# A change to a kernel

A Trainium2 kernel in raw Bass. Each change is traced through the code before it is run; then its result is given, and at the end why.

## The inputs

From the reference program:

~~~python
kernel_name = 'mk_conv_seq_d4_conv_nchw256_r4_f172ab'
~~~

The reference program's inputs, by name, type and shape:

~~~text
x: float32 [8, 64, 16, 16]
L0_conv_Wq: float32 [8, 64]
L0_conv_bq: float32 [8]
L0_conv_Wk: float32 [8, 64]
L0_conv_bk: float32 [8]
L0_conv_Wv: float32 [32, 64]
L0_conv_bv: float32 [32]
L0_conv_Wo: float32 [64, 32]
L0_conv_bo: float32 [64]
L0_conv_gamma: float32 [1]
L1_conv_Wq: float32 [8, 64]
L1_conv_bq: float32 [8]
L1_conv_Wk: float32 [8, 64]
L1_conv_bk: float32 [8]
L1_conv_Wv: float32 [64, 64]
L1_conv_bv: float32 [64]
L2_conv_gamma0: float32 [64]
L2_conv_beta0: float32 [64]
L2_conv_w0: float32 [64, 64, 3, 3]
L2_conv_gamma1: float32 [64]
L2_conv_beta1: float32 [64]
L2_conv_w1: float32 [64, 64, 3, 3]
L3_conv_weight: float32 [4, 4, 16]
L3_conv_bias: float32 [4, 16]
~~~

## The kernel

This version passes the check below.

~~~python
from contextlib import ExitStack
import concourse.bass as bass
import numpy as np
from concourse import mybir
F32 = mybir.dt.float32
F16 = mybir.dt.float16
BF16 = mybir.dt.bfloat16
U32 = mybir.dt.uint32
ALU = mybir.AluOpType
ACT = mybir.ActivationFunctionType
AX = mybir.AxisListType
P = 128
B, C, H, W = 8, 64, 16, 16
G = 2
PAIRS = B // G
N = H * W
CH = N // P
FREE = PAIRS * N
LAYERS = 2
ITERS = LAYERS * PAIRS
CQ = C // 8
CV = C // 2
PARTS = ((0, 0), (0, 1), (1, 0), (1, 1), (0, 2), (2, 0), (1, 2), (2, 1))
SPLIT = 3
DEPTH = 4
TAPS = 9
WP = W + 2
IMG = (H + 2) * WP
HALF = 512
Q = 4
CJ = C // Q
NTOT = B * N
BN_EPS = 1e-5
WARM = (4, 15, 2, 14, 3, 15)
WARM_START = (8, 4, 4, 4)
WARM_ATTENTION = 4
FP16_ROOM = 128.0
(P_BQ0, P_BK0, P_BQ1, P_BK1, P_GAMMA, P_BO, P_BV0, P_BV1, P_BNG0, P_BNB0, P_BNG1, P_BNB1,
 P_BIAS3, P_MQ1, P_MQ2, P_MK1, P_MK2) = range(17)
P_W3 = 17
P_COLS = P_W3 + Q * Q
K_ID = 0
K_MH = K_ID + P
K_FIRST = K_MH + 1
K_AVG = K_FIRST
K_DIF = K_AVG + P
K_REP = K_DIF + P
K_ONES = K_REP + Q * P
K_MASKJ = K_ONES + P
K_MASKF = K_MASKJ + C
K_HOT = K_MASKF + P
K_EPSN = K_HOT + Q
K_COLS = K_EPSN + C + 1
SHIFTS = SPLIT * G * CH
A_Q0, A_K0, A_V0, A_O0, A_Q1, A_K1, A_V1 = (P * n for n in range(7))
A_COLS = 7 * P
def constants():
    part = np.arange(P)
    same_c = part[:, None] % C == part[None, :] % C
    same_g = part[:, None] // C == part[None, :] // C
    k = np.zeros((P, K_COLS), np.float32)
    k[:, K_ID:K_ID + P] = np.eye(P)
    k[:, K_AVG:K_AVG + P] = 0.5 * same_c
    k[:, K_DIF:K_DIF + P] = np.where(same_c, np.where(same_g, 0.5, -0.5), 0)
    for q in range(Q):
        k[:C, K_REP + q * P:K_REP + (q + 1) * P] = (
            (part[:C, None] // CJ == q) & (part[:C, None] % CJ == part[None, :] % CJ))
    k[:, K_ONES:K_ONES + P] = 1.0 / (P * C * TAPS)
    k[:, K_MASKJ:K_MASKJ + C] = part[:, None] % CJ == part[None, :C] % CJ
    k[:, K_MASKF:K_MASKF + P] = same_g & (part[:, None] % CJ == part[None, :] % CJ)
    k[:, K_HOT:K_HOT + Q] = (part[:, None] % C) // CJ == np.arange(Q)
    k[:C, K_EPSN:K_EPSN + C] = BN_EPS * NTOT * np.eye(C)
    k[:, K_MH] = -0.5
    return k
def selectors():
    rows = np.arange(SHIFTS)[:, None, None] % (G * CH)
    return np.broadcast_to(rows == np.arange(G * CH)[None, :, None], (SHIFTS, G * CH, P)).astype(np.float32)
def build(nc, x, attn_w, params, consts, select, conv_w, out):
    with ExitStack() as ctx:
        def sb(name, shape, dt=F32):
            return ctx.enter_context(nc.sbuf_tensor(name, shape, dt))
        def sem(name):
            return ctx.enter_context(nc.semaphore(name))
        xs = [sb(f"x{n}", [P, FREE]) for n in range(LAYERS + 1)]
        aw = sb("aw", [P, A_COLS])
        prm = sb("prm", [P, P_COLS])
        kst = sb("kst", [P, K_COLS])
        sel = sb("sel", [SHIFTS, G * CH, P])
        cw = [sb(f"cw{n}", [P, TAPS, C]) for n in range(2)]
        wv0 = sb("wv0", [P, P])
        const0 = sb("const0", [P, 1])
        proj = sb("proj", [P, 2, 2, N])
        cut1 = sb("cut1", [P, 2, N], BF16)
        rest = sb("rest", [P, 2, N])
        cut2 = sb("cut2", [P, 2, N], BF16)
        qk = sb("qk", [P, DEPTH, 2, N], BF16)
        vt = sb("vt", [P, 2, CH, P])
        negmax = sb("negmax", [P, 2, G * CH])
        junk = sb("junk", [P, G * CH, N], BF16)
        total = sb("total", [P, 2, G * CH])
        lntot = sb("lntot", [P, 2, G * CH])
        shift = sb("shift", [P, G * CH])
        shift_r = sb("shift_r", [P, G * CH])
        shift_p = sb("shift_p", [P, 2, SPLIT, G * CH], BF16)
        shift_t = sb("shift_t", [SHIFTS, 2, P], BF16)
        sel16 = sb("sel16", [SHIFTS, G * CH, P], BF16)
        probs = sb("probs", [P, 2, G, CH, N])
        ident16 = sb("ident16", [P, P], BF16)
        stats = [sb(f"stats{n}", [P, 6 * k]) for n, k in ((0, PAIRS), (1, PAIRS), (2, 1))]
        mv = [sb(f"mv{n}", [P, 2]) for n in range(3)]
        comb = [sb(f"comb{n}", [P, 3]) for n in range(2)]
        pre = sb("pre", [P, 1])
        var = [sb(f"var{n}", [P, 1]) for n in range(2)]
        rstd = [sb(f"rstd{n}", [P, 1]) for n in range(2)]
        bn_s = [sb(f"bn_s{n}", [P, 1]) for n in range(2)]
        bn_b = [sb(f"bn_b{n}", [P, 1]) for n in range(2)]
        bn_t = [sb(f"bn_t{n}", [P, 8]) for n in range(2)]
        sign = [sb(f"sign{n}", [P, TAPS, C]) for n in range(2)]
        taps = [sb(f"taps{n}", [P, TAPS, C], BF16) for n in range(2)]
        wabs = [sb(f"wabs{n}", [P, 1]) for n in range(2)]
        emean = sb("emean", [P, 2])
        act32 = sb("act32", [P, FREE])
        conv_in = [[sb(f"conv_in{n}{g}", [P, PAIRS, H + 2, WP], F16) for g in range(G)] for n in range(2)]
        xc = sb("xc", [P, FREE])
        yc = sb("yc", [P, FREE])
        warm = sb("warm", [P, HALF], BF16)
        yt = sb("yt", [P, FREE // P, G, C + 1])
        gmask = sb("gmask", [C, Q, CJ])
        cov = sb("cov", [C, Q + 1])
        dmean = sb("dmean", [P, 1])
        means = sb("means", [P, Q])
        dd = sb("dd", [P, Q, Q])
        own = sb("own", [P, Q])
        bias3 = sb("bias3", [P, 1])
        tt = sb("tt", [P, Q, 2 * Q])
        upd = sb("upd", [P, Q, 2 * Q])
        inv = sb("inv", [P, Q - 1])
        dpiv = sb("dpiv", [P, 1])
        piv = sb("piv", [P, 1])
        prod = sb("prod", [P, Q, Q])
        coef = sb("coef", [P, Q])
        placed = sb("placed", [P, G, Q, CJ])
        final_w = sb("final_w", [P, G, Q, CJ])
        res = sb("res", [P, FREE])
        banks = [ctx.enter_context(nc.psum_tensor(f"bank{n}", [P, HALF], F32)) for n in range(8)]
        pb_qk, pb_v, pb_pv = banks[0], banks[1], banks[3]
        pb_shift = pb_v[:].bitcast(BF16)[:, 4 * P:5 * P]
        pb_s, pb_t = [banks[n] for n in (2, 4, 5)], banks[6:8]
        pb_conv = [[banks[n] for n in ns] for ns in ((0, 1, 4, 5), (6, 7, 2, 0))]
        pb_small = banks[3]
        pb_e = banks[2]
        pb_yt = banks[4:6]
        pb_gram = banks[1]
        pb_out = pb_conv[1]
        pb_warm = banks[6]
        E_COL = HALF // 2
        R_COL = 8
        D_COL = R_COL + Q * (Q + 1)
        x_in = [sem(f"x_in{n}") for n in range(PAIRS)]
        qk0_in, vo0_in, aw1_in = sem("qk0_in"), sem("vo0_in"), sem("aw1_in")
        prm_in, id_in, sel_in, kst_in = sem("prm_in"), sem("id_in"), sem("sel_in"), sem("kst_in")
        cw_in = [sem(f"cw_in{n}") for n in range(2)]
        pads_set = sem("pads_set")
        wv0_mm, wv0_set, const0_set = sem("wv0_mm"), sem("wv0_set"), sem("const0_set")
        qk_mm, qk_out = sem("qk_mm"), sem("qk_out")
        v_mm, v_out = sem("v_mm"), sem("v_out")
        s_mm, max_out = sem("s_mm"), sem("max_out")
        parts_out = sem("parts_out")
        total_out, ln_out, shift_out = sem("total_out"), sem("ln_out"), sem("shift_out")
        rows_mm, rows_out = sem("rows_mm"), sem("rows_out")
        id16_set, sel_set = sem("id16_set"), sem("sel_set")
        pow2_out = sem("pow2_out")
        cut_out, rest_out = sem("cut_out"), sem("rest_out")
        t_mm, exp_out = sem("t_mm"), sem("exp_out")
        pv_mm, x_out = sem("pv_mm"), sem("x_out")
        dve_step, w3_set = sem("dve_step"), sem("w3_set")
        sign_out, taps_out = sem("sign_out"), sem("taps_out")
        wabs_out, e_out = sem("wabs_out"), sem("e_out")
        bn_v = sem("bn_v")
        comb_mm = sem("comb_mm")
        var_out, rstd_out, bn_out = sem("var_out"), sem("rstd_out"), sem("bn_out")
        act_out, hi0_out, hi1_out, lo_out = sem("act_out"), sem("hi0_out"), sem("hi1_out"), sem("lo_out")
        conv_mm = sem("conv_mm")
        yc_out = sem("yc_out")
        yt_mm, yt_out = sem("yt_mm"), sem("yt_out")
        gram_mm, cov_out, rep_mm = sem("gram_mm"), sem("cov_out"), sem("rep_mm")
        piv_in, piv_out = sem("piv_in"), sem("piv_out")
        fw_out, fin_mm, stored = sem("fw_out"), sem("fin_mm"), sem("stored")
        bias_mm, bias_out = sem("bias_mm"), sem("bias_out")
        res_act, res_dve = sem("res_act"), sem("res_dve")
        ones_set, dmean_out, warm_set = sem("ones_set"), sem("dmean_out"), sem("warm_set")
        block = ctx.enter_context(nc.Block())
        def x_of(i):
            lay, b = divmod(i, PAIRS)
            return xs[lay][:, b * N:(b + 1) * N]
        def wait_x(eng, i):
            if i < PAIRS:
                eng.wait_ge(x_in[i], 16)
            else:
                eng.wait_ge(x_out, i - PAIRS + 1)
        def lanes(g):
            return slice(g * C, (g + 1) * C)
        def quarter(q):
            return slice(q * N, (q + 1) * N)
        def padded(t, rows, q):
            return t[rows, q, 1:H + 1, 1:W + 1]
        def img(ap):
            return ap.rearrange("p (r w) -> p r w", r=H)
        @block.sync
        def _(sp):
            sp.dma_start(xs[0][:, quarter(0)], x[:, quarter(0)]).then_inc(x_in[0], 16)
            sp.dma_start(prm[:], params).then_inc(prm_in, 16)
            for b in range(1, PAIRS):
                sp.dma_start(xs[0][:, quarter(b)], x[:, quarter(b)]).then_inc(x_in[b], 16)
            for n in range(2):
                sp.dma_start(cw[n][:], conv_w[n].rearrange("p (t c) -> p t c", t=TAPS)).then_inc(cw_in[n], 16)
            for k in range(PAIRS):
                sp.wait_ge((res_act, res_dve)[k % 2], k // 2 + 1)
                sp.dma_start(out[:, quarter(k)], res[:, quarter(k)]).then_inc(stored, 16)
            sp.wait_ge(stored, 16 * PAIRS)
        @block.gpsimd
        def _(pool):
            zeroed = [t[:].rearrange("p b r w -> p (b r w)").bitcast(U32) for t in conv_in[0] + conv_in[1]]
            nc.gpsimd.memset(yt[:, :, :, C:C + 1], 1.0).then_inc(ones_set, 1)
            for i in range(ITERS):
                pool.wait_ge(cut_out, 2 * i + 2)
                if i >= 1:
                    pool.wait_ge(parts_out, i)
                nc.gpsimd.tensor_tensor(rest[:], proj[:, i % 2], cut1[:], ALU.subtract).then_inc(rest_out, 1)
                if i < len(zeroed):
                    nc.gpsimd.memset(zeroed[i], 0).then_inc(pads_set, 1)
                if i in (4, 5):
                    n = i - 4
                    pool.wait_ge(sign_out, n + 1)
                    pool.wait_ge(pow2_out, n + 1)
                    nc.gpsimd.tensor_scalar(taps[n][:], sign[n][:], bn_t[n][:, 2:3], 1.0,
                                            ALU.mult, ALU.mult).then_inc(taps_out, 1)
            pool.wait_ge(id_in, 16)
            mh = kst[:, K_MH:K_MH + 1]
            for n in range(2):
                pool.wait_ge(var_out, n + 1)
                nc.gpsimd.tensor_tensor(rstd[n][:], var[n][:], mh, ALU.pow).then_inc(rstd_out, 1)
            pool.wait_ge(piv_in, 1)
            nc.gpsimd.tensor_tensor(piv[:], dpiv[:], mh, ALU.pow).then_inc(piv_out, 1)
        @block.scalar
        def _(act):
            act.dma_start(aw[:, A_Q0:A_V0], attn_w[:, A_Q0:A_V0]).then_inc(qk0_in, 16)
            act.dma_start(aw[:, A_V0:A_Q1], attn_w[:, A_V0:A_Q1]).then_inc(vo0_in, 16)
            act.dma_start(kst[:, 0:K_FIRST], consts[:, 0:K_FIRST]).then_inc(id_in, 16)
            act.dma_start(sel[:], select).then_inc(sel_in, 16)
            act.dma_start(aw[:, A_Q1:], attn_w[:, A_Q1:]).then_inc(aw1_in, 16)
            act.dma_start(kst[:, K_FIRST:], consts[:, K_FIRST:]).then_inc(kst_in, 16)
            nc.scalar.preload_act_table_set("natural_log_exp_and_others")
            act.wait_ge(prm_in, 16)
            def value_weights():
                act.wait_ge(wv0_mm, 1)
                nc.scalar.activation(wv0[:], pb_e[:, 0:P], ACT.Identity,
                                     scale=prm[:, P_GAMMA:P_GAMMA + 1]).then_inc(wv0_set, 1)
            def project_out(i):
                act.wait_ge(qk_mm, i + 1)
                if i >= 2:
                    act.wait_ge(parts_out, i - 1)
                bq, bk = (P_BQ0, P_BK0) if i < PAIRS else (P_BQ1, P_BK1)
                for o, bias in enumerate((bq, bk)):
                    nc.scalar.activation(proj[:, i % 2, o, :], pb_qk[:, o * N:(o + 1) * N], ACT.Identity,
                                         bias=prm[:, bias:bias + 1]).then_inc(qk_out, 1)
            def totals(i, g):
                if i >= 2:
                    act.wait_ge(shift_out, i - 1)
                act.wait_ge(max_out, 2 * i + g + 1)
                for t in range(CH):
                    n = g * CH + t
                    nc.scalar.activation(junk[:, n, :], pb_s[(2 * i + g) % 3][:, t * N:(t + 1) * N], ACT.Exp,
                                         bias=negmax[:, i % 2, n:n + 1],
                                         accum_out=total[:, i % 2, n:n + 1]).then_inc(total_out, 1)
                if g == 1:
                    act.wait_ge(total_out, 4 * i + 4)
                    nc.scalar.activation(lntot[:, i % 2, :], total[:, i % 2, :], ACT.Ln).then_inc(ln_out, 1)
            def exps(i):
                if i >= 2:
                    act.wait_ge(pv_mm, i - 1)
                for g in range(G):
                    act.wait_ge(t_mm, 2 * i + g + 1)
                    nc.scalar.activation(probs[:, i % 2, g], pb_t[g][:].rearrange("p (t n) -> p t n", t=CH),
                                         ACT.Exp).then_inc(exp_out, 1)
            def values_out(i):
                act.wait_ge(v_mm, i + 1)
                if i >= 2:
                    act.wait_ge(pv_mm, i - 1)
                nc.scalar.activation(vt[:, i % 2], pb_v[:, 0:CH * P].rearrange("p (t c) -> p t c", t=CH),
                                     ACT.Identity).then_inc(v_out, 1)
            def shift_rows(i):
                act.wait_ge(rows_mm, i + 1)
                if i >= 2:
                    act.wait_ge(t_mm, 2 * (i - 1))
                nc.scalar.activation(shift_t[:, i % 2, :], pb_shift[0:SHIFTS],
                                     ACT.Identity).then_inc(rows_out, 1)
            for i in range(-3, ITERS):
                if 0 <= i + 1 < ITERS:
                    totals(i + 1, 0)
                if i >= 0:
                    shift_rows(i)
                if 0 <= i + 1 < ITERS:
                    values_out(i + 1)
                if i + 3 < ITERS:
                    project_out(i + 3)
                if i >= 0:
                    exps(i)
                if 0 <= i + 1 < ITERS:
                    totals(i + 1, 1)
                if i == -3:
                    value_weights()
                if i == -1:
                    for n in range(2):
                        act.wait_ge(cw_in[n], 16)
                        nc.scalar.activation(sign[n][:], cw[n][:], ACT.Sign).then_inc(sign_out, 1)
            for n in range(2):
                act.wait_ge(bn_out, n + 1)
                for q in range(PAIRS):
                    src = xs[LAYERS][:, quarter(q)] if n == 0 else pb_conv[0][q][:, 0:N]
                    if n == 1:
                        act.wait_ge(lo_out, 2 * q + 2)
                    nc.scalar.activation(act32[:, quarter(q)], src, ACT.Relu, scale=bn_s[n][:],
                                         bias=bn_b[n][:]).then_inc(act_out, 1)
                    if n == 0 and q == 0:
                        act.wait_ge(pads_set, 4)
                    rows = lanes(1)
                    nc.scalar.activation(padded(conv_in[n][1], rows, q), img(src[rows]), ACT.Relu,
                                         scale=bn_s[n][rows], bias=bn_b[n][rows]).then_inc(hi1_out, 1)
            act.wait_ge(ones_set, 1)
            for q in range(PAIRS):
                act.wait_ge(yt_mm, q + 1)
                nc.scalar.activation(yt[:, 2 * q:2 * q + 2, :, 0:C],
                                     pb_yt[q % 2][:, 0:2 * P].rearrange("p (k g c) -> p k g c", k=2, g=G),
                                     ACT.Identity).then_inc(yt_out, 1)
            act.wait_ge(bias_out, 1)
            for q in range(0, PAIRS, 2):
                act.wait_ge(fin_mm, q + 1)
                nc.scalar.activation(res[:, quarter(q)], pb_out[q][:, 0:N], ACT.Identity,
                                     bias=bias3[:]).then_inc(res_act, 1)
        @block.tensor
        def _(pe):
            mm = nc.tensor.matmul
            ident = kst[:, K_ID:K_ID + P]
            def value_weights():
                pe.wait_ge(vo0_in, 16)
                pe.wait_ge(prm_in, 16)
                mm(pb_e[:, 0:P], aw[0:C, A_V0:A_V0 + P], aw[0:C, A_O0:A_O0 + P], start=True, stop=True)
                mm(pb_e[:, P:P + 1], aw[0:C, A_O0:A_O0 + P], prm[0:C, P_BV0:P_BV0 + 1],
                   start=True, stop=True).then_inc(wv0_mm, 1)
            def keep_warm(count, bank=pb_warm):
                for _ in range(count):
                    mm(bank[:], warm[:, 0:P], warm[:], start=True, stop=True)
            def project(i):
                wait_x(pe, i)
                if i >= 1:
                    pe.wait_ge(qk_out, 2 * i)
                if i in (0, PAIRS):
                    pe.wait_ge(qk0_in if i == 0 else aw1_in, 16)
                q0, k0 = (A_Q0, A_K0) if i < PAIRS else (A_Q1, A_K1)
                mm(pb_qk[:, 0:N], aw[:, q0:q0 + P], x_of(i), start=True, stop=True)
                mm(pb_qk[:, N:2 * N], aw[:, k0:k0 + P], x_of(i), start=True, stop=True).then_inc(qk_mm, 1)
            def values(i):
                if i >= PAIRS:
                    wait_x(pe, i)
                if i >= 1:
                    pe.wait_ge(v_out, i)
                if i >= 2:
                    pe.wait_ge(rows_out, i - 1)
                if i == 0:
                    pe.wait_ge(wv0_set, 1)
                wv = wv0[:] if i < PAIRS else aw[:, A_V1:A_V1 + P]
                for t in range(CH):
                    last = mm(pb_v[:, t * P:(t + 1) * P], x_of(i)[:, t * P:(t + 1) * P], wv,
                              start=True, stop=True)
                last.then_inc(v_mm, 1)
            def scores(i):
                pe.wait_ge(parts_out, i + 1)
                for g in range(G):
                    unit = 2 * i + g
                    if unit >= 3:
                        pe.wait_ge(total_out, CH * (unit - 2))
                    if i == 0 and g == 0:
                        pe.wait_ge(const0_set, 1)
                    rows = slice(C * g, C * (g + 1))
                    for t in range(CH):
                        last = mm(pb_s[unit % 3][:, t * N:(t + 1) * N], qk[rows, i % DEPTH, 0, t * P:(t + 1) * P],
                                  qk[rows, i % DEPTH, 1, :], start=True, stop=True)
                    last.then_inc(s_mm, 1)
            def scores_t(i):
                pe.wait_ge(rows_out, i + 1)
                if i == 0:
                    pe.wait_ge(sel_set, 1)
                for g in range(G):
                    if i >= 1:
                        pe.wait_ge(exp_out, 2 * i - 1 + g)
                    rows = slice(C * g, C * (g + 1))
                    for t in range(CH):
                        mm(pb_t[g][:, t * N:(t + 1) * N], qk[rows, i % DEPTH, 1, t * P:(t + 1) * P],
                           qk[rows, i % DEPTH, 0, :], start=True, stop=True, skip_group_check=True)
                        for u in range(CH):
                            col = t * N + u * P
                            last = mm(pb_t[g][:, col:col + P], sel16[:, g * CH + u, :], shift_t[:, i % 2, :],
                                      start=False, stop=True, skip_group_check=True)
                    last.then_inc(t_mm, 1)
            def shifts_to_rows(i):
                pe.wait_ge(shift_out, i + 1)
                if i == 0:
                    pe.wait_ge(id16_set, 1)
                nc.tensor.transpose(pb_shift[0:SHIFTS],
                                    shift_p[:, i % 2].rearrange("p s n -> p (s n)"),
                                    ident16[:]).then_inc(rows_mm, 1)
            def mix(i):
                pe.wait_ge(v_out, i + 1)
                if i >= 1:
                    pe.wait_ge(x_out, i)
                if i == PAIRS:
                    pe.wait_ge(kst_in, 16)
                    pe.wait_ge(wabs_out, 2)
                    for n in range(2):
                        mm(pb_pv[:, E_COL + n:E_COL + n + 1], kst[:, K_ONES:K_ONES + P], wabs[n][:],
                           start=True, stop=True)
                for g in range(G):
                    pe.wait_ge(exp_out, 2 * i + g + 1)
                    for t in range(CH):
                        last = mm(pb_pv[g * C:(g + 1) * C, 0:N], vt[:, i % 2, t, g * C:(g + 1) * C],
                                  probs[:, i % 2, g, t, :], start=(t == 0), stop=(t == CH - 1))
                last.then_inc(pv_mm, 1)
            pe.wait_ge(warm_set, 1)
            keep_warm(WARM_START[0], pb_pv)
            for i in range(-3, ITERS):
                if i + 3 < ITERS:
                    project(i + 3)
                if i == -3:
                    value_weights()
                if i < 0:
                    keep_warm(WARM_START[i + 4], pb_pv)
                if i + 3 >= ITERS:
                    pe.wait_ge(qk_out, 2 * ITERS)
                    keep_warm(WARM_ATTENTION, pb_qk)
                if i >= 0:
                    shifts_to_rows(i)
                    scores_t(i)
                if 0 <= i + 2 < ITERS:
                    scores(i + 2)
                if i >= 0:
                    mix(i)
                if 0 <= i + 2 < ITERS:
                    values(i + 2)
            def combine(n):
                mm(pb_small[:, 0:2], kst[:, K_AVG:K_AVG + P], mv[n][:], start=True, stop=True)
                mm(pb_small[:, 2:3], kst[:, K_DIF:K_DIF + P], mv[n][:, 0:1], start=True,
                   stop=True).then_inc(comb_mm, 1)
            def conv_taps(n, q, some):
                for k in some:
                    dy, dx = divmod(k, 3)
                    for g in range(G):
                        last = mm(img(pb_conv[n][q][lanes(g), 0:N]), taps[n][:, k, :],
                                  conv_in[n][g][:, q, dy:dy + H, dx:dx + W],
                                  start=(k == 0), stop=(k == TAPS - 1))
                if k == TAPS - 1:
                    last.then_inc(conv_mm, 1)
            def conv(n, q):
                pe.wait_ge(lo_out, 2 * (n * PAIRS + q + 1))
                conv_taps(n, q, range(TAPS))
            def transposed(q):
                pe.wait_ge(yc_out, q + 1)
                if q >= 2:
                    pe.wait_ge(yt_out, q - 1)
                for k in range(2):
                    col = (2 * q + k) * P
                    last = nc.tensor.transpose(pb_yt[q % 2][:, k * P:(k + 1) * P], yc[:, col:col + P], ident)
                last.then_inc(yt_mm, 1)
            def gram(q):
                pe.wait_ge(yt_out, q + 1)
                for k in range(2 * q, 2 * q + 2):
                    for g in range(G):
                        last = mm(pb_gram[0:C, 0:C + 1], yt[:, k, g, 0:C], yt[:, k, g, :], start=False,
                                  stop=(q == PAIRS - 1 and k == 2 * q + 1 and g == G - 1))
                if q == PAIRS - 1:
                    last.then_inc(gram_mm, 1)
            keep_warm(WARM[0], pb_qk)
            pe.wait_ge(bn_v, 1)
            pe.wait_ge(x_out, ITERS)
            combine(0)
            keep_warm(WARM[1], pb_qk)
            pe.wait_ge(taps_out, 2)
            for q in range(PAIRS):
                conv(0, q)
            keep_warm(WARM[2])
            pe.wait_ge(bn_v, 2)
            combine(1)
            keep_warm(WARM[3])
            conv(1, 0)
            conv(1, 1)
            pe.wait_ge(bn_v, 3)
            mm(pb_small[:, 0:1], kst[:, K_AVG:K_AVG + P], mv[2][:, 0:1], start=True, stop=True).then_inc(comb_mm, 1)
            conv(1, 2)
            mm(pb_gram[0:C, 0:C + 1], kst[0:C, K_ID:K_ID + C], kst[0:C, K_EPSN:K_EPSN + C + 1],
               start=True, stop=False)
            transposed(0)
            pe.wait_ge(lo_out, 4 * PAIRS)
            conv_taps(1, PAIRS - 1, range(0, 4))
            gram(0)
            transposed(1)
            conv_taps(1, PAIRS - 1, range(4, TAPS))
            transposed(2)
            gram(1)
            transposed(3)
            gram(2)
            gram(3)
            keep_warm(WARM[4])
            pe.wait_ge(cov_out, 2)
            for q in range(Q):
                mm(pb_small[:, R_COL + q * (Q + 1):R_COL + (q + 1) * (Q + 1)],
                   kst[0:C, K_REP + q * P:K_REP + (q + 1) * P], cov[:], start=True, stop=True)
            mm(pb_small[:, D_COL:D_COL + 1], kst[0:C, K_AVG:K_AVG + P], cov[:, Q:Q + 1],
               start=True, stop=True).then_inc(rep_mm, 1)
            keep_warm(WARM[5])
            pe.wait_ge(fw_out, 1)
            pe.wait_ge(dmean_out, 1)
            mix_w = final_w[:].rearrange("p g q j -> p (g q j)")
            mm(pb_small[:, D_COL + 1:D_COL + 2], mix_w, dmean[:], start=True, stop=True).then_inc(bias_mm, 1)
            for q in range(PAIRS):
                mm(pb_out[q][:, 0:N], mix_w, yc[:, quarter(q)], start=True, stop=True).then_inc(fin_mm, 1)
        @block.vector
        def _(dve):
            ve = nc.vector
            steps = [0]
            def step(ins):
                ins.then_inc(dve_step, 1)
                steps[0] += 1
                dve.wait_ge(dve_step, steps[0])
            ve.memset(warm[:].bitcast(U32), 0).then_inc(warm_set, 1)
            dve.wait_ge(prm_in, 16)
            def power_of_two(n):
                t, col = bn_t[n], (P_BNG0, P_BNG1)[n]
                step(ve.tensor_reduce(t[:, 0:1], prm[:, col:col + 2], AX.X, ALU.max, apply_absolute_value=True))
                step(ve.tensor_scalar(t[:, 1:2], t[:, 0:1], 1e-30, 1.0 / FP16_ROOM, ALU.max, ALU.mult))
                step(ve.tensor_scalar(t[:, 2:3].bitcast(U32), t[:, 1:2].bitcast(U32), 0x7F800000, None,
                                      ALU.bitwise_and))
                ve.reciprocal(t[:, 3:4], t[:, 2:3]).then_inc(pow2_out, 1)
                dve.wait_ge(pow2_out, n + 1)
                step(ve.tensor_scalar(t[:, 4:6], prm[:, col:col + 2], t[:, 3:4], None, ALU.mult))
            def layer_constants():
                dve.wait_ge(wv0_set, 1)
                ve.tensor_scalar(const0[:], pb_e[:, P:P + 1], prm[:, P_BO:P_BO + 1],
                                 prm[:, P_GAMMA:P_GAMMA + 1], ALU.add, ALU.mult).then_inc(const0_set, 1)
                dve.wait_ge(id_in, 16)
                ve.tensor_copy(ident16[:], kst[:, K_ID:K_ID + P]).then_inc(id16_set, 1)
                dve.wait_ge(sel_in, 16)
                ve.tensor_copy(sel16[:], sel[:]).then_inc(sel_set, 1)
            def weight_sums():
                for n in range(2):
                    dve.wait_ge(cw_in[n], 16)
                    ve.tensor_reduce(wabs[n][:], cw[n][:], AX.XY, ALU.add,
                                     apply_absolute_value=True).then_inc(wabs_out, 1)
                ve.tensor_copy(tt[:, :, Q:2 * Q],
                               prm[:, P_W3:P_W3 + Q * Q].rearrange("p (i r) -> p i r", i=Q)).then_inc(w3_set, 1)
            def maxima(i, g):
                if i >= 2:
                    dve.wait_ge(shift_out, i - 1)
                dve.wait_ge(s_mm, 2 * i + g + 1)
                ve.tensor_reduce(negmax[:, i % 2, g * CH:(g + 1) * CH],
                                 pb_s[(2 * i + g) % 3][:].rearrange("p (t n) -> p t n", t=CH),
                                 AX.X, ALU.max, negate=True).then_inc(max_out, 1)
            def cut_first(i):
                dve.wait_ge(qk_out, 2 * i + 2)
                if i >= 1:
                    dve.wait_ge(rest_out, i)
                for o, m in enumerate((P_MQ1, P_MK1)):
                    ve.tensor_scalar(cut1[:, o], proj[:, i % 2, o], prm[:, m:m + 1], None,
                                     ALU.mult).then_inc(cut_out, 1)
            def cut_second(i):
                dve.wait_ge(rest_out, i + 1)
                for o, m in enumerate((P_MQ2, P_MK2)):
                    last = ve.tensor_scalar(cut2[:, o], rest[:, o], prm[:, m:m + 1], None, ALU.mult)
                step(last)
                if i >= DEPTH:
                    dve.wait_ge(t_mm, 2 * (i - DEPTH + 1))
                ve.tensor_tensor(qk[:, i % DEPTH], rest[:], cut2[:], ALU.subtract).then_inc(parts_out, 1)
            def shifts(i):
                dve.wait_ge(ln_out, i + 1)
                if i >= 2:
                    dve.wait_ge(rows_mm, i - 1)
                p = shift_p[:, i % 2]
                ve.tensor_tensor(shift[:], negmax[:, i % 2, :], lntot[:, i % 2, :], ALU.subtract)
                step(ve.tensor_tensor(p[:, 0, :], negmax[:, i % 2, :], lntot[:, i % 2, :], ALU.subtract))
                ve.tensor_tensor(shift_r[:], shift[:], p[:, 0, :], ALU.subtract)
                step(ve.tensor_tensor(p[:, 1, :], shift[:], p[:, 0, :], ALU.subtract))
                ve.tensor_tensor(p[:, 2, :], shift_r[:], p[:, 1, :], ALU.subtract).then_inc(shift_out, 1)
            def add_shortcut(i):
                lay, b = divmod(i, PAIRS)
                dve.wait_ge(pv_mm, i + 1)
                const = const0[:] if lay == 0 else prm[:, P_BV1:P_BV1 + 1]
                if i == PAIRS:
                    ve.tensor_copy(emean[:], pb_pv[:, E_COL:E_COL + 2]).then_inc(e_out, 1)
                cols = slice(b * N, (b + 1) * N)
                ve.scalar_tensor_tensor(xs[lay + 1][:, cols], pb_pv[:, 0:N], const, xs[lay][:, cols],
                                        ALU.add, ALU.add).then_inc(x_out, 1)
            def statistics(i):
                b = i - PAIRS
                dve.wait_ge(x_out, i + 1)
                step(ve.bn_stats(stats[0][:, 6 * b:6 * b + 6], xs[LAYERS][:, b * N:(b + 1) * N]))
                if i == PAIRS:
                    dve.wait_ge(e_out, 1)
                    step(ve.tensor_scalar(bn_t[1][:, 4:5], bn_t[1][:, 4:5], emean[:, 0:1], None, ALU.mult))
                    step(ve.tensor_tensor(bn_t[1][:, 6:7], emean[:, 0:1], emean[:, 0:1], ALU.mult))
            for i in range(-3, ITERS + 1):
                if i >= 1:
                    add_shortcut(i - 1)
                if 0 <= i < ITERS:
                    shifts(i)
                if 0 <= i + 2 < ITERS:
                    cut_second(i + 2)
                if 0 <= i + 1 < ITERS:
                    maxima(i + 1, 1)
                if i + 3 < ITERS:
                    cut_first(i + 3)
                if 0 <= i + 2 < ITERS:
                    maxima(i + 2, 0)
                if i > PAIRS:
                    statistics(i - 1)
                if i == -3:
                    layer_constants()
                if i == -2:
                    power_of_two(0)
                if i == -1:
                    weight_sums()
                    power_of_two(1)
            dve.wait_ge(kst_in, 16)
            for n in range(2):
                if n == 1:
                    for q in range(PAIRS):
                        dve.wait_ge(conv_mm, q + 1)
                        step(ve.bn_stats(stats[1][:, 6 * q:6 * q + 6], pb_conv[0][q][:, 0:N]))
                ve.bn_aggr(mv[n][:], stats[n][:]).then_inc(bn_v, 1)
                dve.wait_ge(comb_mm, n + 1)
                t = bn_t[n]
                step(ve.tensor_copy(comb[n][:], pb_small[:, 0:3]))
                c = comb[n]
                step(ve.scalar_tensor_tensor(var[n][:], c[:, 2:3], c[:, 2:3], c[:, 1:2], ALU.mult, ALU.add))
                factor = 1.0 if n == 0 else t[:, 6:7]
                ve.tensor_scalar(var[n][:], var[n][:], factor, BN_EPS, ALU.mult, ALU.add).then_inc(var_out, 1)
                dve.wait_ge(rstd_out, n + 1)
                step(ve.tensor_tensor(bn_s[n][:], t[:, 4:5], rstd[n][:], ALU.mult))
                ve.scalar_tensor_tensor(bn_b[n][:], c[:, 0:1], bn_s[n][:], t[:, 5:6], ALU.mult, ALU.subtract,
                                        reverse1=True).then_inc(bn_out, 1)
                dve.wait_ge(pads_set, 4)
                for q in range(PAIRS):
                    at = n * PAIRS + q
                    dve.wait_ge(act_out, at + 1)
                    ve.tensor_copy(padded(conv_in[n][0], lanes(0), q),
                                   img(act32[lanes(0), quarter(q)])).then_inc(hi0_out, 1)
                    for g, hi_out in enumerate((hi0_out, hi1_out)):
                        dve.wait_ge(hi_out, at + 1)
                        ve.tensor_tensor(padded(conv_in[n][g], lanes(1 - g), q),
                                         img(act32[lanes(g), quarter(q)]), padded(conv_in[n][g], lanes(g), q),
                                         ALU.subtract).then_inc(lo_out, 1)
            first = quarter(0)
            dve.wait_ge(conv_mm, PAIRS + 1)
            step(ve.scalar_tensor_tensor(yc[:, first], pb_conv[1][0][:, 0:N], emean[:, 1:2],
                                         xs[LAYERS][:, first], ALU.mult, ALU.add))
            step(ve.bn_stats(stats[2][:], yc[:, first]))
            ve.bn_aggr(mv[2][:], stats[2][:]).then_inc(bn_v, 1)
            dve.wait_ge(comb_mm, 3)
            step(ve.tensor_copy(pre[:], pb_small[:, 0:1]))
            ve.tensor_scalar(yc[:, first], yc[:, first], pre[:], None, ALU.subtract).then_inc(yc_out, 1)
            step(ve.tensor_scalar(xc[:, N:], xs[LAYERS][:, N:], pre[:], None, ALU.subtract))
            for q in range(1, PAIRS):
                dve.wait_ge(conv_mm, PAIRS + q + 1)
                ve.scalar_tensor_tensor(yc[:, quarter(q)], pb_conv[1][q][:, 0:N], emean[:, 1:2],
                                        xc[:, quarter(q)], ALU.mult, ALU.add).then_inc(yc_out, 1)
            dve.wait_ge(gram_mm, 1)
            ve.tensor_copy(cov[:, Q:Q + 1], pb_gram[0:C, C:C + 1]).then_inc(cov_out, 1)
            step(ve.tensor_tensor(gmask[:].rearrange("p q j -> p (q j)"), pb_gram[0:C, 0:C],
                                  kst[0:C, K_MASKJ:K_MASKJ + C], ALU.mult))
            ve.tensor_reduce(cov[:, 0:Q], gmask[:], AX.X, ALU.add).then_inc(cov_out, 1)
            dve.wait_ge(rep_mm, 1)
            dve.wait_ge(w3_set, 1)
            rep = pb_small[:, R_COL:R_COL + Q * (Q + 1)].rearrange("p (i r) -> p i r", i=Q)
            step(ve.tensor_scalar(means[:], rep[:, :, Q], 1.0 / NTOT, None, ALU.mult))
            step(ve.tensor_tensor(dd[:], means[:].unsqueeze(2).to_broadcast([P, Q, Q]),
                                  means[:].unsqueeze(1).to_broadcast([P, Q, Q]), ALU.mult))
            step(ve.scalar_tensor_tensor(tt[:, :, 0:Q], rep[:, :, 0:Q], 1.0 / NTOT, dd[:], ALU.mult,
                                         ALU.subtract))
            for j in range(Q - 1):
                left, rows = Q - 1 - j, 2 * Q - 1 - j
                step(ve.reciprocal(inv[:, j:j + 1], tt[:, j, j:j + 1]))
                col = tt[:, j:j + 1, j + 1:].to_broadcast([P, left, rows])
                lij = tt[:, j, j + 1:Q].unsqueeze(2).to_broadcast([P, left, rows])
                step(ve.scalar_tensor_tensor(upd[:, j + 1:, j + 1:], col, inv[:, j:j + 1], lij,
                                             ALU.mult, ALU.mult))
                step(ve.tensor_tensor(tt[:, j + 1:, j + 1:], tt[:, j + 1:, j + 1:], upd[:, j + 1:, j + 1:],
                                      ALU.subtract))
            hot = kst[:, K_HOT:K_HOT + Q]
            diag = tt[:].rearrange("p i r -> p (i r)")[:, 0:(Q - 1) * (2 * Q + 1) + 1:2 * Q + 1]
            step(ve.tensor_tensor(own[:], diag, hot, ALU.mult))
            ve.tensor_reduce(dpiv[:], own[:], AX.X, ALU.add).then_inc(piv_in, 1)
            step(ve.tensor_tensor(prod[:], tt[:, :, Q:2 * Q].rearrange("p i r -> p r i"),
                                  hot.unsqueeze(1).to_broadcast([P, Q, Q]), ALU.mult))
            step(ve.tensor_reduce(coef[:], prod[:], AX.X, ALU.add))
            ve.tensor_scalar(dmean[:], pb_small[:, D_COL:D_COL + 1], -2.0 / NTOT, None,
                             ALU.mult).then_inc(dmean_out, 1)
            spread = coef[:].unsqueeze(1).unsqueeze(3).to_broadcast([P, G, Q, CJ])
            step(ve.tensor_tensor(placed[:], kst[:, K_MASKF:K_MASKF + P]
                                  .rearrange("p (g q j) -> p g q j", g=G, q=Q), spread, ALU.mult))
            dve.wait_ge(piv_out, 1)
            ve.tensor_scalar(final_w[:], placed[:], piv[:], None, ALU.mult).then_inc(fw_out, 1)
            dve.wait_ge(bias_mm, 1)
            ve.tensor_scalar(bias3[:], pb_small[:, D_COL + 1:D_COL + 2], prm[:, P_BIAS3:P_BIAS3 + 1], None,
                             ALU.add).then_inc(bias_out, 1)
            dve.wait_ge(bias_out, 1)
            for q in range(1, PAIRS, 2):
                dve.wait_ge(fin_mm, q + 1)
                ve.tensor_scalar(res[:, quarter(q)], pb_out[q][:, 0:N], bias3[:], None,
                                 ALU.add).then_inc(res_dve, 1)
def kernel(**inputs):
    import concourse.bacc as bacc
    from concourse.bass_utils import run_bass_kernel_spmd
    a = {name: np.asarray(v) for name, v in inputs.items()}
    def halves(m):
        return np.concatenate([m, m], axis=0)
    def diagonal(m, rows=C):
        out = np.zeros((P, P), m.dtype)
        out[0:m.shape[0], 0:m.shape[1]] = m
        out[rows:rows + m.shape[0], C:C + m.shape[1]] = m
        return out
    x = a["x"].reshape(G, PAIRS, C, N).transpose(0, 2, 1, 3).reshape(P, FREE)
    def groups(m):
        out = np.zeros(m.shape[:-1] + (C,), m.dtype)
        for n in range(len(PARTS)):
            out[..., n * CQ:(n + 1) * CQ] = m
        return out
    attn_w = np.concatenate([
        diagonal(groups(a["L0_conv_Wq"].T)), diagonal(groups(a["L0_conv_Wk"].T)),
        diagonal(a["L0_conv_Wv"], CV), diagonal(a["L0_conv_Wo"].T, CV),
        diagonal(groups(a["L1_conv_Wq"].T)), diagonal(groups(a["L1_conv_Wk"].T)),
        diagonal(a["L1_conv_Wv"].T)], axis=1)
    params = np.zeros((P, P_COLS), np.float32)
    for g in range(G):
        row = g * C
        for lay, (pq, pk) in enumerate(((P_BQ0, P_BK0), (P_BQ1, P_BK1))):
            params[row:row + C, pq] = groups(a[f"L{lay}_conv_bq"])
            params[row:row + C, pk] = groups(a[f"L{lay}_conv_bk"])
        for n, (part_q, part_k) in enumerate(PARTS):
            at = slice(row + n * CQ, row + (n + 1) * CQ)
            params[at, P_MQ1], params[at, P_MQ2] = part_q >= 1, part_q == 2
            params[at, P_MK1], params[at, P_MK2] = part_k >= 1, part_k == 2
        params[g * CV:(g + 1) * CV, P_BV0] = a["L0_conv_bv"]
    params[:, P_GAMMA] = a["L0_conv_gamma"][0]
    for col, name in ((P_BO, "L0_conv_bo"), (P_BV1, "L1_conv_bv"), (P_BNG0, "L2_conv_gamma0"),
                      (P_BNB0, "L2_conv_beta0"), (P_BNG1, "L2_conv_gamma1"), (P_BNB1, "L2_conv_beta1")):
        params[:, col] = halves(a[name])
    params[:, P_BIAS3] = halves(a["L3_conv_bias"].reshape(C))
    w3 = a["L3_conv_weight"].transpose(2, 1, 0).reshape(CJ, Q * Q)
    params[:, P_W3:P_W3 + Q * Q] = np.concatenate([w3] * (G * Q), axis=0)
    conv_w = [halves(a[f"L2_conv_w{n}"].reshape(C, C, TAPS).transpose(1, 2, 0).reshape(C, TAPS * C))
              for n in range(2)]
    nc = bacc.Bacc("TRN2", target_bir_lowering=False, num_devices=1)
    arrays = {"x_in": x, "attn_w": attn_w, "params": params, "consts": constants(),
              "select": selectors().reshape(SHIFTS, G * CH * P),
              "conv_w0": conv_w[0], "conv_w1": conv_w[1]}
    arrays = {name: np.ascontiguousarray(v) for name, v in arrays.items()}
    t = {name: nc.dram_tensor(name, v.shape, mybir.dt.from_np(v.dtype), kind="ExternalInput").ap()
         for name, v in arrays.items()}
    out = nc.dram_tensor("out", (P, FREE), F32, kind="ExternalOutput").ap()
    build(nc, t["x_in"], t["attn_w"], t["params"], t["consts"],
          t["select"].rearrange("p (n m) -> p n m", n=G * CH), [t["conv_w0"], t["conv_w1"]], out)
    r = run_bass_kernel_spmd(nc, [arrays], core_ids=[0])
    got = r.results[0]["out"]
    return got.reshape(G, C, PAIRS, N).transpose(0, 2, 1, 3).reshape(B, C, H, W)
~~~

## The check

Each version is built for the chip and then run in the instruction-level simulator with its race detector on. The run must end, and the outputs must be finite and agree with the reference within bounds. A version can fail by a data race, a semaphore race, a deadlock, NaN or inf, wrong values, a read of memory that it has not written, or a refusal by the build. The simulator fills memory that was never written with NaN and refuses most reads of bytes that still belong to an earlier tile. The race detector takes semaphore waits and drains, with what follows from them, as order. Queue order serves between TensorE's matmuls and transposes, except in the row-tile case below; on another engine it does not order a compute instruction's write after an earlier compute instruction's read, whatever the distance. It also counts as data races, when nothing orders them, two engines on one PSUM bank and 32-partition quadrant, reads included; two matmuls from different row tiles of one tiling mode into one bank and quadrant; and two Pool instructions in which different Q7 cores both read or both write the same 16 partitions, the cores being counted from each operand's start partition. A wait on an engine's compute instruction covers its earlier compute instructions. Most reads of SBUF or PSUM bytes last written under another tensor's name are refused, padding included.

## Change 1, to the kernel above

~~~diff
--- before.py
+++ after.py
@@ -153,7 +153,7 @@
         pb_gram = banks[1]
         pb_out = pb_conv[1]
         pb_warm = banks[6]
-        E_COL = HALF // 2
+        pb_mean = banks[7]
         R_COL = 8
         D_COL = R_COL + Q * (Q + 1)
         x_in = [sem(f"x_in{n}") for n in range(PAIRS)]
@@ -175,7 +175,7 @@
         pv_mm, x_out = sem("pv_mm"), sem("x_out")
         dve_step, w3_set = sem("dve_step"), sem("w3_set")
         sign_out, taps_out = sem("sign_out"), sem("taps_out")
-        wabs_out, e_out = sem("wabs_out"), sem("e_out")
+        wabs_out, e_mm = sem("wabs_out"), sem("e_mm")
         bn_v = sem("bn_v")
         comb_mm = sem("comb_mm")
         var_out, rstd_out, bn_out = sem("var_out"), sem("rstd_out"), sem("bn_out")
@@ -210,10 +210,16 @@
         def _(sp):
             sp.dma_start(xs[0][:, quarter(0)], x[:, quarter(0)]).then_inc(x_in[0], 16)
             sp.dma_start(prm[:], params).then_inc(prm_in, 16)
-            for b in range(1, PAIRS):
+            sp.dma_start(aw[:, A_V0:A_Q1], attn_w[:, A_V0:A_Q1]).then_inc(vo0_in, 16)
+            sp.dma_start(xs[0][:, quarter(1)], x[:, quarter(1)]).then_inc(x_in[1], 16)
+            sp.dma_start(kst[:, 0:K_FIRST], consts[:, 0:K_FIRST]).then_inc(id_in, 16)
+            sp.dma_start(sel[:], select).then_inc(sel_in, 16)
+            for b in range(2, PAIRS):
                 sp.dma_start(xs[0][:, quarter(b)], x[:, quarter(b)]).then_inc(x_in[b], 16)
+            sp.dma_start(aw[:, A_Q1:], attn_w[:, A_Q1:]).then_inc(aw1_in, 16)
             for n in range(2):
                 sp.dma_start(cw[n][:], conv_w[n].rearrange("p (t c) -> p t c", t=TAPS)).then_inc(cw_in[n], 16)
+            sp.dma_start(kst[:, K_FIRST:], consts[:, K_FIRST:]).then_inc(kst_in, 16)
             for k in range(PAIRS):
                 sp.wait_ge((res_act, res_dve)[k % 2], k // 2 + 1)
                 sp.dma_start(out[:, quarter(k)], res[:, quarter(k)]).then_inc(stored, 16)
@@ -229,12 +235,11 @@
                 nc.gpsimd.tensor_tensor(rest[:], proj[:, i % 2], cut1[:], ALU.subtract).then_inc(rest_out, 1)
                 if i < len(zeroed):
                     nc.gpsimd.memset(zeroed[i], 0).then_inc(pads_set, 1)
-                if i in (4, 5):
-                    n = i - 4
-                    pool.wait_ge(sign_out, n + 1)
-                    pool.wait_ge(pow2_out, n + 1)
-                    nc.gpsimd.tensor_scalar(taps[n][:], sign[n][:], bn_t[n][:, 2:3], 1.0,
-                                            ALU.mult, ALU.mult).then_inc(taps_out, 1)
+            for n in range(2):
+                pool.wait_ge(sign_out, n + 1)
+                pool.wait_ge(pow2_out, n + 1)
+                nc.gpsimd.tensor_scalar(taps[n][:], sign[n][:], bn_t[n][:, 2:3], 1.0,
+                                        ALU.mult, ALU.mult).then_inc(taps_out, 1)
             pool.wait_ge(id_in, 16)
             mh = kst[:, K_MH:K_MH + 1]
             for n in range(2):
@@ -245,11 +250,6 @@
         @block.scalar
         def _(act):
             act.dma_start(aw[:, A_Q0:A_V0], attn_w[:, A_Q0:A_V0]).then_inc(qk0_in, 16)
-            act.dma_start(aw[:, A_V0:A_Q1], attn_w[:, A_V0:A_Q1]).then_inc(vo0_in, 16)
-            act.dma_start(kst[:, 0:K_FIRST], consts[:, 0:K_FIRST]).then_inc(id_in, 16)
-            act.dma_start(sel[:], select).then_inc(sel_in, 16)
-            act.dma_start(aw[:, A_Q1:], attn_w[:, A_Q1:]).then_inc(aw1_in, 16)
-            act.dma_start(kst[:, K_FIRST:], consts[:, K_FIRST:]).then_inc(kst_in, 16)
             nc.scalar.preload_act_table_set("natural_log_exp_and_others")
             act.wait_ge(prm_in, 16)
             def value_weights():
@@ -310,10 +310,10 @@
                     totals(i + 1, 1)
                 if i == -3:
                     value_weights()
-                if i == -1:
-                    for n in range(2):
-                        act.wait_ge(cw_in[n], 16)
-                        nc.scalar.activation(sign[n][:], cw[n][:], ACT.Sign).then_inc(sign_out, 1)
+                if i in (ITERS - 3, ITERS - 2):
+                    n = i - (ITERS - 3)
+                    act.wait_ge(cw_in[n], 16)
+                    nc.scalar.activation(sign[n][:], cw[n][:], ACT.Sign).then_inc(sign_out, 1)
             for n in range(2):
                 act.wait_ge(bn_out, n + 1)
                 for q in range(PAIRS):
@@ -414,12 +414,6 @@
                 pe.wait_ge(v_out, i + 1)
                 if i >= 1:
                     pe.wait_ge(x_out, i)
-                if i == PAIRS:
-                    pe.wait_ge(kst_in, 16)
-                    pe.wait_ge(wabs_out, 2)
-                    for n in range(2):
-                        mm(pb_pv[:, E_COL + n:E_COL + n + 1], kst[:, K_ONES:K_ONES + P], wabs[n][:],
-                           start=True, stop=True)
                 for g in range(G):
                     pe.wait_ge(exp_out, 2 * i + g + 1)
                     for t in range(CH):
@@ -483,6 +477,11 @@
             pe.wait_ge(bn_v, 1)
             pe.wait_ge(x_out, ITERS)
             combine(0)
+            pe.wait_ge(wabs_out, 2)
+            for n in range(2):
+                last = mm(pb_mean[:, n:n + 1], kst[:, K_ONES:K_ONES + P], wabs[n][:],
+                          start=True, stop=True)
+            last.then_inc(e_mm, 1)
             keep_warm(WARM[1], pb_qk)
             pe.wait_ge(taps_out, 2)
             for q in range(PAIRS):
@@ -550,13 +549,10 @@
                 ve.tensor_copy(ident16[:], kst[:, K_ID:K_ID + P]).then_inc(id16_set, 1)
                 dve.wait_ge(sel_in, 16)
                 ve.tensor_copy(sel16[:], sel[:]).then_inc(sel_set, 1)
-            def weight_sums():
-                for n in range(2):
-                    dve.wait_ge(cw_in[n], 16)
-                    ve.tensor_reduce(wabs[n][:], cw[n][:], AX.XY, ALU.add,
-                                     apply_absolute_value=True).then_inc(wabs_out, 1)
-                ve.tensor_copy(tt[:, :, Q:2 * Q],
-                               prm[:, P_W3:P_W3 + Q * Q].rearrange("p (i r) -> p i r", i=Q)).then_inc(w3_set, 1)
+            def weight_sum(n):
+                dve.wait_ge(cw_in[n], 16)
+                ve.tensor_reduce(wabs[n][:], cw[n][:], AX.XY, ALU.add,
+                                 apply_absolute_value=True).then_inc(wabs_out, 1)
             def maxima(i, g):
                 if i >= 2:
                     dve.wait_ge(shift_out, i - 1)
@@ -593,8 +589,6 @@
                 lay, b = divmod(i, PAIRS)
                 dve.wait_ge(pv_mm, i + 1)
                 const = const0[:] if lay == 0 else prm[:, P_BV1:P_BV1 + 1]
-                if i == PAIRS:
-                    ve.tensor_copy(emean[:], pb_pv[:, E_COL:E_COL + 2]).then_inc(e_out, 1)
                 cols = slice(b * N, (b + 1) * N)
                 ve.scalar_tensor_tensor(xs[lay + 1][:, cols], pb_pv[:, 0:N], const, xs[lay][:, cols],
                                         ALU.add, ALU.add).then_inc(x_out, 1)
@@ -602,10 +596,6 @@
                 b = i - PAIRS
                 dve.wait_ge(x_out, i + 1)
                 step(ve.bn_stats(stats[0][:, 6 * b:6 * b + 6], xs[LAYERS][:, b * N:(b + 1) * N]))
-                if i == PAIRS:
-                    dve.wait_ge(e_out, 1)
-                    step(ve.tensor_scalar(bn_t[1][:, 4:5], bn_t[1][:, 4:5], emean[:, 0:1], None, ALU.mult))
-                    step(ve.tensor_tensor(bn_t[1][:, 6:7], emean[:, 0:1], emean[:, 0:1], ALU.mult))
             for i in range(-3, ITERS + 1):
                 if i >= 1:
                     add_shortcut(i - 1)
@@ -623,14 +613,18 @@
                     statistics(i - 1)
                 if i == -3:
                     layer_constants()
-                if i == -2:
-                    power_of_two(0)
-                if i == -1:
-                    weight_sums()
-                    power_of_two(1)
+                if i in (ITERS - 3, ITERS - 2):
+                    weight_sum(i - (ITERS - 3))
+                    power_of_two(i - (ITERS - 3))
+            ve.tensor_copy(tt[:, :, Q:2 * Q],
+                           prm[:, P_W3:P_W3 + Q * Q].rearrange("p (i r) -> p i r", i=Q)).then_inc(w3_set, 1)
             dve.wait_ge(kst_in, 16)
             for n in range(2):
                 if n == 1:
+                    dve.wait_ge(e_mm, 1)
+                    step(ve.tensor_copy(emean[:], pb_mean[:, 0:2]))
+                    step(ve.tensor_scalar(bn_t[1][:, 4:5], bn_t[1][:, 4:5], emean[:, 0:1], None, ALU.mult))
+                    step(ve.tensor_tensor(bn_t[1][:, 6:7], emean[:, 0:1], emean[:, 0:1], ALU.mult))
                     for q in range(PAIRS):
                         dve.wait_ge(conv_mm, q + 1)
                         step(ve.bn_stats(stats[1][:, 6 * q:6 * q + 6], pb_conv[0][q][:, 0:N]))
~~~

### Trace

1. The hunks, in order. ITERS = 8, PAIRS = 4.
- `E_COL` goes; `pb_mean = banks[7]` is new. Bank 7 is also `pb_t[1]` and `pb_conv[1][1]` (`pb_out[1]`).
- Semaphore `e_out` is replaced by `e_mm`.
- Sync queue: takes over the loads with `vo0_in`, `id_in`, `sel_in`, `aw1_in`, `kst_in`; `kst[:, K_FIRST:]` is issued last.
- Pool: the `taps[n]` products move from trips 4 and 5 to after the loop.
- ACT: five DMAs removed; the `qk0_in` load stays.
- ACT: `sign[n]` moves from trip -1 to trips 5 and 6.
- PE `mix`: the block at `i == PAIRS` goes, with `pe.wait_ge(kst_in, 16)` and `pe.wait_ge(wabs_out, 2)`.
- PE tail: after `combine(0)`, a wait on `wabs_out`, two matmuls into `pb_mean[:, n:n + 1]`, increment of `e_mm`.
- DVE: `weight_sums` becomes `weight_sum(n)`; the `emean` copy leaves `add_shortcut`; the `bn_t[1]` scaling leaves `statistics`.
- DVE: `weight_sum` and `power_of_two` at trips 5 and 6; the `tt` copy after the loop; the `emean` block at `n == 1`.

2. DMAs. Each moved load keeps its own semaphore and increments by 16; none is dropped or doubled (x quarters 0, 1, then 2 and 3). All are plain fp32 copies and all stand before the first `sp.wait_ge`. The Trainium skill, "DMA: Bandwidth & Descriptors", states that completion does not follow issue order; here each load is awaited at the full 16 on its own semaphore. Those waits for `vo0_in`, `id_in`, `sel_in`, `aw1_in`, `x_in` are untouched.

3. The removed `pe.wait_ge(kst_in, 16)`. PE reads `kst[:, K_AVG:...]` and `K_DIF` in `combine(0)`, then `K_ONES`, later `K_EPSN`, `K_REP`. K_FIRST = 129 = K_AVG, so all belong to the `kst_in` load. Is the first read still ordered? PE has `pe.wait_ge(bn_v, 1)` before `combine(0)`. The increment comes from `ve.bn_aggr(mv[n][:], stats[n][:]).then_inc(bn_v, 1)` at n = 0, and `dve.wait_ge(kst_in, 16)` stands before the `for n in range(2)` loop that holds it. Chain: load, DVE wait, `bn_aggr`, `bn_v` = 1, `combine(0)`. No PE read of those columns comes earlier: `ident` in `transposed` is later and in the first part, and `keep_warm` reads `warm`. The DVE wait closes it.

4. Bank 7 against attention. The last prior users are `scores_t(7)` (PE write) and `exps(7)` with g = 1 (ACT read of `pb_t[1]`, bringing `exp_out` to 16). `mix(7)` has `pe.wait_ge(exp_out, 2 * i + g + 1)` = 16 at g = 1, before the new matmuls. The ACT read is therefore complete. Between PE writes: `scores_t` mixes row ranges, but `exps(7)` waited on `t_mm` = 16, so those writes are ordered by semaphores too.

5. The two matmuls. `K_ONES` is [128, 128] fp32, `wabs[n]` is [128, 1] fp32, outputs are columns 0 and 1. Each has `start=True`. The Trainium skill, "PSUM — Partial Sum Buffer", states that this clears bits, not data, so column 0 survives the second matmul. `wabs_out` reaches 1 at DVE trip 5 and 2 at trip 6; the wait for 2 covers both. `e_mm` is attached to the last matmul, and matmuls complete in program order.

6. DVE read `pb_mean[:, 0:2]`. It follows `dve.wait_ge(e_mm, 1)`. Does another engine touch bank 7 in that window? PE: `keep_warm(WARM[1], pb_qk)` uses bank 0, `conv(0, q)` banks 0, 1, 4, 5, `keep_warm(WARM[2])` and `WARM[3]` bank 6, `combine` bank 3. The next write is `conv(1, 1)`, after `pe.wait_ge(bn_v, 2)` and `lo_out` ≥ 12. The second `bn_v` increment is the `bn_aggr` at n = 1, issued after the `step` on the copy. ACT touches banks 0, 1, 4, 5 at that stage; it never reads bank 7 again, as `pb_out[1]` goes to DVE. The bytes were written under `bank7`, the name that reads them.

7. `emean` and `bn_t[1]`. `power_of_two(1)` at trip 6 ends with a `step` writing `t[:, 4:6]`. At n = 1 the copy, the scaling of column 4 and the square in column 6 each sit in a `step`. Their readers, `factor = t[:, 6:7]`, `t[:, 4:5]` and `emean[:, 1:2]`, come later in the same pass or after it. For n = 0 the factor is 1.0 and `bn_t[0][:, 4:6]` comes from trip 5, with no use of `emean`. The scaling runs once, so the values are those of the original.

8. `power_of_two(n)` at trips 5, 6: `dve.wait_ge(pow2_out, n + 1)` sees 1 then 2, in order. `prm_in` was awaited at the top. The `steps` counter is raised at trace time in issue order, so moved steps keep matching counts. Its neighbours `statistics(i - 1)` and `add_shortcut` touch `stats[0]` and `xs`, disjoint from `wabs` and `bn_t`.

9. Pool. Its loop needs `cut_out` = 16, from `cut_first(7)` at DVE trip 4, and `parts_out` = 7, from `cut_second(6)` at trip 4. Then it waits on `sign_out` and `pow2_out`. Does a cycle arise? ACT `sign[0]` follows `totals(6, 1)` at trip 5 and `sign[1]` follows `totals(7, 1)` at trip 6. These need `scores(7)`, hence `parts_out` = 8, hence `cut_second(7)` at DVE trip 5, which needs `rest_out` = 8, given by Pool inside its loop. Nothing on ACT or DVE up to trip 6 waits on `taps_out`, `rstd_out` or later Pool work. `var_out` = 1 comes after both `pow2_out` increments, and PE's `taps_out` ≥ 2 wait follows `combine(0)`. `taps[n]` reads `bn_t[n][:, 2:3]`, written before the reciprocal that increments `pow2_out`; the later DVE writes hit columns 4 to 6. Both `taps` instructions start at partition 0 over 128 partitions, so each core keeps its own 16. `pads_set` still reaches 4 at trips 0 to 3.

10. ACT `sign`: waits on `cw_in[n]`, increments `sign_out` to 1 then 2; `sign[n]` is written once and read only by Pool after that wait. `cw[n]` is in SBUF and only read by ACT and DVE. The table loads around `ACT.Sign` are placed by the builder and the function is the same as before; only its position among the `Exp` calls differs.

11. DVE n = 1 wait on `e_mm`: PE reaches it after `bn_v` = 1, `x_out` = 8 and `wabs_out` = 2, all produced earlier by DVE. The `tt[:, :, Q:2 * Q]` copy increments `w3_set` once, and `dve.wait_ge(w3_set, 1)` stands before the elimination reads it. With the old block gone from `mix(4)`, bank 3 keeps `x_out` ≥ i and `pv_mm` as its guards.

12. Weighing. No fault was followed to a failure. The riskiest access is PE's read of `kst[:, K_AVG:]` in `combine(0)` without its own `kst_in` wait; `dve.wait_ge(kst_in, 16)` followed by `bn_v` = 1 closes it. Next is bank 7, closed by `exp_out` = 16 before and `bn_v` = 2 after. The version is expected to pass.

Verdict before the run: it passes the check (chance of passing: 90 in 100).

### Result

The version passed the check.

## Why change 1 passed

A near version failed with a data race:

~~~text
PsumBankConflict: PSUM bank conflict (core 0): DVE READ(bank3) and the earlier PE WRITE(bank3) both use PSUM bank 3, partitions 0-31, and nothing orders them: the earlier instruction is PE instruction #242 and engine DVE is only synchronized with PE instructions through #240.
Prior Instruction I-724 :  PE Matmult out=[dt.float32@bank3_set+5:[[512, 128], [1, 1]]] in=[dt.float32@wabs1_set:[[1, 128], [1, 1]], dt.float32@kst_set+897:[[1286, 128], [1, 128]]] start_tensor_calc=True stop_tensor_calc=True tile_size=(128, 128) tile_position=(0, 0)  update:S[e_mm]++1
[cut]
~~~

From that version to this one:

~~~diff
--- before.py
+++ after.py
@@ -154,5 +154,5 @@
         pb_out = pb_conv[1]
         pb_warm = banks[6]
-        E_COL = 4
+        pb_mean = banks[7]
         R_COL = 8
         D_COL = R_COL + Q * (Q + 1)
@@ -480,5 +480,5 @@
             pe.wait_ge(wabs_out, 2)
             for n in range(2):
-                last = mm(pb_small[:, E_COL + n:E_COL + n + 1], kst[:, K_ONES:K_ONES + P], wabs[n][:],
+                last = mm(pb_mean[:, n:n + 1], kst[:, K_ONES:K_ONES + P], wabs[n][:],
                           start=True, stop=True)
             last.then_inc(e_mm, 1)
@@ -623,5 +623,5 @@
                 if n == 1:
                     dve.wait_ge(e_mm, 1)
-                    step(ve.tensor_copy(emean[:], pb_small[:, E_COL:E_COL + 2]))
+                    step(ve.tensor_copy(emean[:], pb_mean[:, 0:2]))
                     step(ve.tensor_scalar(bn_t[1][:, 4:5], bn_t[1][:, 4:5], emean[:, 0:1], None, ALU.mult))
                     step(ve.tensor_tensor(bn_t[1][:, 6:7], emean[:, 0:1], emean[:, 0:1], ALU.mult))
~~~

The easiest place to break was the PSUM bank chosen for the two mean matmuls placed right after `combine(0)`. `comb_mm` is incremented by the second matmul of `combine`, and DVE then runs `ve.tensor_copy(comb[n][:], pb_small[:, 0:3])` after `dve.wait_ge(comb_mm, n + 1)` alone. The near version wrote `pb_small[:, E_COL + n:E_COL + n + 1]` with `E_COL = 4`, which is bank 3. The message fits: I-724 writes `bank3_set+5` from `wabs1_set` as PE instruction #242, and DVE is synchronized only through #240, the last matmul of `combine(0)`. The message is cut before naming the DVE read, but that `comb` copy is the only DVE read of bank 3 between `x_out` = 8, which PE awaits before `combine(0)`, and `dve.wait_ge(e_mm, 1)`. Columns 0 to 2 and 4 to 5 are disjoint, but the message counts bank and quadrant. The Trainium skill, "PSUM — Partial Sum Buffer", agrees: another address in the same bank and quadrant still collides.

`pb_mean = banks[7]` removes the overlap. `mix(7)` waits for `exp_out` = 16 before the writes, `dve.wait_ge(e_mm, 1)` orders the read, and `conv(1, 1)` follows `pe.wait_ge(bn_v, 2)`. The original wrote the means to bank 3 inside `mix`, after its `x_out` wait and ahead of the matmul carrying `pv_mm`, which `add_shortcut` awaited. Neither version was run on a chip.

The trace in hindsight. The forecast was right. Steps 4 and 6 decided it: they closed bank 7 with `exp_out` = 16 before, and `e_mm` and `bn_v` = 2 after. Step 9 is loose on one point: only `sign[1]` needs `scores(7)`; `sign[0]` needs `scores(6)`, and it follows `cut_second(7)` only through DVE's order ahead of `maxima(6, 1)`. Step 12 ranked the `kst_in` chain as the riskiest access; the near run points to the bank choice, and no step noted that DVE reads bank 3 right after `combine(0)`. Step 10 rested on the builder placing table loads around `ACT.Sign`, which no printed line shows; the pass shows only that the values came out right in the simulator. The pass also confirms step 3's chain through `bn_v` = 1 for the race detector; removing `dve.wait_ge(kst_in, 16)` was not run.

To carry over. When a small matmul is moved to follow a matmul whose semaphore releases a PSUM reader on another engine, check whether it writes the same bank and quadrant as that reader, even in other columns. For the bank it does use, find the wait that ends the previous user and the wait that holds back the next writer.
